# A change to a kernel

A Trainium2 kernel in raw Bass. Each change is traced through the code before it is run; then its result is given, and at the end why.

## The inputs

The reference program's inputs, by name, type and shape:

~~~text
x: float32 [16, 112, 256]
ctx_1024: float32 [16, 375, 256]
mask_Bx1xSxS2_ff1: float32 [16, 1, 112, 375]
g_xattn: float32 [2]
g_ffn: float32 [2]
L0_xattn_Wq: float32 [256, 1024]
L0_xattn_Wk: float32 [256, 1024]
L0_xattn_Wv: float32 [256, 1024]
L0_xattn_Wo: float32 [1024, 256]
L0_xattn_bo: float32 [256]
L0_ffn_w_gate: float32 [768, 256]
L0_ffn_w_up: float32 [768, 256]
L0_ffn_w_down: float32 [256, 768]
L1_xattn_wq_w: float32 [256, 256]
L1_xattn_wq_b: float32 [256]
L1_xattn_wk_w: float32 [256, 256]
L1_xattn_wk_b: float32 [256]
L1_xattn_wv_w: float32 [256, 256]
L1_xattn_wv_b: float32 [256]
L1_xattn_wo_w: float32 [256, 256]
L1_xattn_wo_b: float32 [256]
L1_ffn_norm_weight: float32 [256]
L1_ffn_router_w: float32 [8, 256]
L1_ffn_sw1: float32 [256, 1024]
L1_ffn_sb1: float32 [1024]
L1_ffn_sw2: float32 [1024, 256]
L1_ffn_sb2: float32 [256]
L1_ffn_ew1: float32 [8, 256, 1024]
L1_ffn_eb1: float32 [8, 1024]
L1_ffn_ew2: float32 [8, 1024, 256]
L1_ffn_eb2: float32 [8, 256]
~~~

## The kernel

This version passes the check below. Parts that the changes do not touch are left out, as marked.

~~~python
import concourse.bass as bass
from concourse import mybir
from contextlib import ExitStack
F32 = mybir.dt.float32
F16 = mybir.dt.float16
U32 = mybir.dt.uint32
I32 = mybir.dt.int32
I16, U16 = mybir.dt.int16, mybir.dt.uint16
ALU = mybir.AluOpType
ACT = mybir.ActivationFunctionType
AX = mybir.AxisListType
B, S, D, NC = 16, 112, 256, 375
# ... lines 13 to 23 left out
E = 8
# ... lines 25 to 59 left out
def clear_semaphores(nc):
    used = sorted(nc.released_uncleared_semaphores)
# ... lines 62 to 83 left out
def norm_phase(nc, tag, x_res, ident32, xh, xl, n_out=None, rms_w=None, quant=None, weights=((), 0), start=None,
               quantiser=None):
    with ExitStack() as ctx:
# ... lines 87 to 191 left out
        def _(act):
            def split(i):
                src, hi, lo = loads[i]
                st = stage[:, i % SB, 0:hi.free_size()]
                act.wait_ge(arrived[i % SB], 16 * (i // SB + 1))
                nc.scalar.activation(st, st, ACT.Copy, scale=WS).then_inc(scaled, 1)
                act.wait_ge(scaled, i + 1)
                nc.scalar.activation(hi, st, ACT.Copy).then_inc(w_hi, 1)
            for i in range(min(2, len(loads))):
                split(i)
# ... lines 202 to 207 left out
            for i in range(2, len(loads)):
                split(i)
# ... lines 210 to 242 left out
def attention0_phase(nc, A, x_res, xh, xl, ident32, tanh_g, ctx16, start):
    SC = float(DH0) ** -0.5 / (WS * WS)
    PW = 384
    with ExitStack() as ctx:
# ... lines 247 to 301 left out
        assert len(NUMBER) == len(SEQUENCE) == B * 19
# ... lines 303 to 804 left out
def attention1_phase(nc, A, x_res, xh, xl, ident32, ident16, tanh_g, ctx16, out, kept):
# ... lines 806 to 811 left out
    with ExitStack() as ctx:
# ... lines 813 to 865 left out
        assert len(SEQUENCE) == B * 7
# ... lines 867 to 1112 left out
                nc.vector.tensor_tensor(on[:].rearrange("p (h d) -> p h d", h=H), o[:, :, 0:DH1],
                                        rinv[:].unsqueeze(2).to_broadcast([S, H, DH1]), ALU.mult).then_inc(o_ready, 1)
            dve.wait_ge(bias_ready, 1)
            dve.wait_ge(own_made, 6)
            for par in range(2):
                nc.vector.tensor_scalar(bias_q[:, par, :], bias[:, 0, :], own[:, par:par + 1], None, ALU.mult
                                        ).then_inc(bias_ready, 1)
            nc.vector.tensor_scalar(bo_g[:], bo[:], tanh_g[0:S, 1:2], None, ALU.mult).then_inc(bo_scaled, 1)
            link(nc.vector.tensor_scalar(gate[:], tanh_g[0:S, 1:2], 1.0 / (WS * WS), None, ALU.mult))
            dve.wait_ge(zeroed, CONSTS)
            for name, b in FIRST:
                low(name, b)
            for g in range(SLOTS):
                if g < G:
                    maxima(g)
                for name, b in slot_job(g):
                    low(name, b)
                if 0 <= g - 2 < G and (g - 2) % NP == NP - 1:
                    normalise((g - 2) // NP)
def moe_front_phase(nc, A, x_all, xh, xl, ident32, tanh_g, w1, w2, tile_expert, tile_b1, pick, share, target, xt32,
                    xt_in, rows, out, kept, y, stored):
    LAG, RING = 3, 4
    NW = 4 * (E + 1)
    SHARED = E - 1
    with ExitStack() as ctx:
        sb, ps, sem = make_allocators(nc, ctx)
        norm = x_all[0:S]
        where = norm[:].rearrange("p t d -> p (t d)").bitcast(F16)
        at_row = where[:, 0:2 * B * 128].rearrange("p (n r) -> p n r", r=128)
        at_tile = where[:, 2 * B * 128:2 * B * (128 + 3 * MAXT)].rearrange("p (n a m) -> p n a m", a=3, m=MAXT)
        stage = sb("m_stage", [128, LB, CH])
        stats, mv = sb("m_stats", [S, B, 6]), sb("m_mv", [S, B, 2])
        small = sb("m_small", [S, 8, B])
        nw, nws = sb("m_nw", [128, KD]), sb("m_nws", [128, KD])
        rw32, rw = sb("m_rw32", [128, KD, E]), sb("m_rw", [128, KD, 2, E], F16)
        b2 = sb("m_b2", [E + 1, 2, D], F16)
        wT = sb("m_wT", [E + 1, 2, B, S], F16)
        lg, prob = sb("m_lg", [S, B, E]), sb("m_prob", [S, B, E])
        top, idx = sb("m_top", [S, B, 8]), sb("m_idx", [S, B, 8], U32)
        idxf = sb("m_idxf", [S, B, 2])
        num_e, num_t = sb("m_num_e", [128, E]), sb("m_num_t", [128, MAXT])
        den, rden = sb("m_den", [S, B]), sb("m_rden", [S, B])
        hot = sb("m_hot", [S, 2, B, E])
        both = sb("m_both", [S, B, E], F16)
        part = sb("m_part", [S, 2, B])
        part16 = sb("m_part16", [S, 2, 2, B], F16)
        pos_tile, pos_row = sb("m_pos_tile", [S, 2, B]), sb("m_pos_row", [S, 2, B], F16)
        token, lane = sb("m_token", [S, 2, B], F16), sb("m_lane", [S, 128], F16)
        found_token, unfilled = sb("m_found_token", [128, MAXT]), sb("m_unfilled", [128, MAXT])
        tile_hot = sb("m_tile_hot", [128, MAXT, E])
        wts, tmp = sb("m_wts", [S, B, E]), sb("m_tmp", [S, B, E])
        before, ones = sb("m_before", [S, 128], F16), sb("m_ones", [S, 128], F16)
        sums = sb("m_sums", [128, 2, B, E])
        count = sb("m_count", [128, B, E])
        tiles, ends, base = sb("m_tiles", [128, E]), sb("m_ends", [128, 2, E]), sb("m_base", [128, E])
        slot, pos = sb("m_slot", [S, B, E]), sb("m_pos", [S, 2, B])
        tile_ex = sb("m_tile_ex", [128, MAXT])
        digit, packed = sb("m_digit", [1, MAXT]), sb("m_packed", [1, NPACK])
        b1 = sb("m_b1", [128, E + 1, HC1])
        bsel = sb("m_bsel", [128, MAXT, E])[:]
        reach = bsel[:, :, 0:E - 1]
        gate = sb("m_gate", [S, 1])
        h32 = sb("m_h32", [128, 2, GW])
        hh, hl = sb("m_hh", [128, RING, GW], F16), sb("m_hl", [128, RING, GW], F16)
        b2_32 = y[0][0:E + 1, 0, :]
        p1 = ps("m_p1", [128, 2, 512])
        p2 = ps("m_p2", [128, TG, 512])
        px = ps("m_px", [128, 2, 512])
        names = ("consts", "small_in", "stat_chain", "var_ready", "std_ready", "scale_ready", "normed", "normed_act",
                 "nw_ready", "rw_hi", "rw_ready", "x_transposed", "x_hi", "x_lo", "logits", "summed", "exp_done",
                 "chain", "both_ready", "ranked", "wts_ready", "wt_moved", "wt_hi", "wt_lo", "b2_hi", "b2_ready",
                 "parts_ready", "rows_placed", "tiles_placed", "located", "index_ready", "rows_out",
                 "numbered", "w_hi", "w_lo", "up_done", "relu_done", "h_hi", "h_lo",
                 "down_done", "bias_chain", "added", "gate_made")
        (consts, small_in, stat_chain, var_ready, std_ready, scale_ready, normed, normed_act, nw_ready, rw_hi,
         rw_ready, x_transposed, x_hi, x_lo, logits, summed, exp_done, chain, both_ready, ranked, wts_ready,
         wt_moved, wt_hi, wt_lo, b2_hi, b2_ready, parts_ready, rows_placed, tiles_placed, located, index_ready,
         rows_out, numbered, w_hi, w_lo, up_done, relu_done,
         h_hi, h_lo, down_done, bias_chain, added, gate_made) = (sem(f"m_{n}") for n in names)
        arrived = [sem(f"m_w_in{i}") for i in range(LB)]
# ... lines 1193 to 1200 stand in the diff
            return (E if c < 4 else c // 4 - 1), c % 4
        def place(part, c):
            e, q = source(c)
            e = SHARED if e == E else e
            if q < KD:
                return w1[part][q][:, e, :]
            return w2[:, e, 4 * (q - KD):4 * (q - KD) + 4, part, :]
        def staged(c):
            e, q = source(c)
            st = stage[:, c % LB, :]
            return st if q < KD else st.rearrange("p (j n) -> p j n", n=D)
        def scale_of(c):
            e, q = source(c)
            return nws[:, q:q + 1] if q < KD else WS
        @block.sync
        def _(sp):
            sp.dma_start(nw[:], A["norm_wT"]).then_inc(small_in, 16)
            sp.dma_start(rw32[:], A["router_wT"]).then_inc(small_in, 16)
            sp.dma_start(b2_32, A["b2"]).then_inc(small_in, 16)
            sp.dma_start(b1[:], A["b1T"]).then_inc(small_in, 16)
            def store_rows(g):
                if g < NG // 2:
                    sp.wait_ge(normed, TG * (g + 1))
                else:
                    sp.wait_ge(normed_act, TG * (g + 1 - NG // 2))
                sp.dma_start(rows.rearrange("(t p) d -> p t d", p=S)[:, g * TG:(g + 1) * TG], norm[:, g * TG:(g + 1) * TG]
                             ).then_inc(rows_out, 16)
            for c in range(NW):
                if c in (3, 4):
                    store_rows(2 * (c - 3))
                    store_rows(2 * (c - 3) + 1)
                wait(sp, w_lo, c - LB + 1)
                e, q = source(c)
                sp.dma_start(stage[:, c % LB, :], A["w"][e][:, q * CH:(q + 1) * CH]).then_inc(arrived[c % LB], 16)
        @block.gpsimd
        def _(pool):
            nc.gpsimd.memset(before[:], 1.0).then_inc(numbered, 1)
            pool.wait_ge(numbered, 1)
            nc.gpsimd.affine_select(out=before[:], in_=before[:], compare_op=ALU.is_gt, fill=0.0, base=0,
                                    pattern=[[1, 128]], channel_multiplier=-1).then_inc(consts, 1)
            nc.gpsimd.memset(ones[:], 1.0).then_inc(consts, 1)
            nc.gpsimd.iota(num_e[:], pattern=[[1, E]], base=0, channel_multiplier=0,
                           allow_small_or_imprecise_dtypes=True).then_inc(consts, 1)
            nc.gpsimd.iota(num_t[:], pattern=[[1, MAXT]], base=0, channel_multiplier=0,
                           allow_small_or_imprecise_dtypes=True).then_inc(consts, 1)
            nc.gpsimd.memset(wT[:, 1], 0.0).then_inc(consts, 1)
            nc.gpsimd.memset(wT[:, 0], 1.0).then_inc(consts, 1)
            nc.gpsimd.iota(token[:], pattern=[[0, 2], [S, B]], base=1, channel_multiplier=1,
                           allow_small_or_imprecise_dtypes=True).then_inc(consts, 1)
            nc.gpsimd.iota(lane[:], pattern=[[1, 128]], base=0, channel_multiplier=0,
                           allow_small_or_imprecise_dtypes=True).then_inc(consts, 1)
            pool.wait_ge(rows_out, 16 * NG)
            def add_shared(g):
                pool.wait_ge(added, TG * (g + 1))
                nc.gpsimd.dma_start(out[g * TG:(g + 1) * TG].rearrange("t p d -> p t d"), y[g % 2], accum_op=ALU.add
                                    ).then_inc(stored[g % 2], 16)
            add_shared(0)
            pool.wait_ge(index_ready, 1)
            pool.wait_ge(located, 1)
            for i in range(XR):
                nc.gpsimd.indirect_dma_start(xt32[:, i, :], None, rows,
                                             bass.IndirectOffsetOnAxis(pick[:, i:i + 1], 0)).then_inc(xt_in[i], 16)
            for g in range(1, NG):
                add_shared(g)
            for i in range(XR):
                pool.wait_ge(xt_in[i], 16)
        @block.tensor
        def _(pe):
            def transpose(g):
                if g < 2:
                    pe.wait_ge(normed, TG * (g + 1))
                else:
                    pe.wait_ge(normed_act, TG * (g - 1))
                for k in range(KD):
                    j = g * KD + k
                    wait(pe, x_lo, j - 3)
                    for i in range(TG):
                        mm = nc.tensor.transpose(p2[:, j % 4, i * S:(i + 1) * S],
                                                 norm[:, g * TG + i, k * 128:(k + 1) * 128], ident32[0:S, 0:S])
                    mm.then_inc(x_transposed, 1)
# ... lines 1281 to 1340 left out
                        mm = nc.tensor.matmul(p2[0:S, i, 0:D], a[:, r, ii], w2[:, SHARED, j, b, :],
                                              start=(j == 0 and part == 0), stop=False)
                    if j == HC1 - 1:
                        for part, (a, b) in enumerate(((0, 0), (0, 1), (1, 0))):
                            mm = nc.tensor.matmul(p2[0:S, i, 0:D], wT[:, a, g * TG + i, :], b2[:, b], start=False,
                                                  stop=(part == 2))
                mm.then_inc(down_done, 1)
            for g in range(NG):
                transpose(g)
                if g < NG - 1:
                    up(g)
            route()
            for n in range(LAG, STEPS + LAG):
                if n < STEPS:
                    up(n)
                second(n - LAG)
                if n == RANK_AT:
                    rank()
                if n == MOVE_AT:
                    move_weights()
                if n == FIND_AT:
                    find()
        @block.scalar
        def _(act):
            def split(c):
                act.wait_ge(arrived[c % LB], 16 * (c // LB + 1))
                if c >= NW - 4 + KD:
                    act.wait_ge(down_done, STEPS)
                elif c >= NW - 4:
                    act.wait_ge(up_done, STEPS)
                nc.scalar.activation(place(0, c), staged(c), ACT.Copy, scale=scale_of(c)).then_inc(w_hi, 1)
            def high_x(g):
                for k in range(KD):
                    j = g * KD + k
                    act.wait_ge(x_transposed, j + 1)
                    nc.scalar.activation(xh[:, k, g * GW:(g + 1) * GW], p2[:, j % 4, 0:GW], ACT.Copy).then_inc(x_hi, 1)
            def hidden(n):
                j = n % HC1
                act.wait_ge(up_done, n + 1)
                wait(act, h_lo, n - 1)
                nc.scalar.activation(h32[:, n % 2, :], p1[:, n % 2, 0:GW], ACT.Relu, bias=b1[:, E, j:j + 1],
                                     scale=1.0 / WS).then_inc(relu_done, 1)
                act.wait_ge(relu_done, n + 1)
                wait(act, down_done, n - RING + 1)
                nc.scalar.activation(hh[:, n % RING, :], h32[:, n % 2, :], ACT.Copy).then_inc(h_hi, 1)
            act.wait_ge(small_in, NSMALL)
            nc.scalar.activation(nws[:], nw[:], ACT.Copy, scale=WS).then_inc(nw_ready, 1)
            act.wait_ge(nw_ready, 1)
            for k in range(KD):
                nc.scalar.activation(rw[:, k, 0, :], rw32[:, k, :], ACT.Copy, scale=nws[:, k:k + 1]).then_inc(rw_hi, 1)
            split(0)
            act.wait_ge(var_ready, 1)
            nc.scalar.activation(small[:, 1, :], small[:, 0, :], ACT.Sqrt).then_inc(std_ready, 1)
            split(1)
            act.wait_ge(var_ready, 2)
            nc.scalar.activation(small[:, 4, :], small[:, 3, :], ACT.Sqrt).then_inc(std_ready, 1)
            nc.scalar.activation(b2[:, 0], b2_32, ACT.Copy, scale=WS).then_inc(b2_hi, 1)
            act.wait_ge(scale_ready, 1)
            act.wait_ge(kept, 16 * B)
            for t in range(HALF, B):
                nc.scalar.activation(norm[:, t, 0:D], norm[:, t, 0:D], ACT.Identity, bias=small[:, 7, t:t + 1],
                                     scale=small[:, 6, t:t + 1]).then_inc(normed_act, 1)
                if t % 4 == 3:
                    high_x(t // 4 - 2)
            high_x(2)
            hidden(0)
            high_x(3)
            hidden(1)
            split(2)
            act.wait_ge(summed, 1)
            nc.scalar.activation(prob[:], lg[:], ACT.Exp, scale=-1.0 / WS).then_inc(exp_done, 1)
            hidden(2)
            split(3)
            for n in range(3, STEPS):
                hidden(n)
                for c in CHUNKS.get(n, ()):
                    split(c)
                if n == MOVE_AT:
                    act.wait_ge(consts, 8)
                    for g in range(NG):
# ... lines 1421 to 1427 stand in the diff
            def split(c):
                dve.wait_ge(w_hi, c + 1)
                nc.vector.scalar_tensor_tensor(out=place(1, c), in0=staged(c), scalar=scale_of(c), in1=place(0, c),
                                               op0=ALU.mult, op1=ALU.subtract).then_inc(w_lo, 1)
            def low_x(g):
                for k in range(KD):
                    j = g * KD + k
                    dve.wait_ge(x_hi, j + 1)
                    nc.vector.tensor_tensor(xl[:, k, g * GW:(g + 1) * GW], p2[:, j % 4, 0:GW],
                                            xh[:, k, g * GW:(g + 1) * GW], ALU.subtract).then_inc(x_lo, 1)
            def low(n):
                dve.wait_ge(h_hi, n + 1)
                nc.vector.tensor_tensor(hl[:, n % RING, :], h32[:, n % 2, :], hh[:, n % RING, :], ALU.subtract
                                        ).then_inc(h_lo, 1)
            def add(g):
                dve.wait_ge(down_done, g * HC1 + HC1)
                wait(dve, stored[g % 2], 16 * (g // 2))
                for i in range(TG):
                    nc.vector.tensor_scalar(y[g % 2][:, i, :], p2[0:S, i, 0:D], gate[:], None, ALU.mult).then_inc(added, 1)
            def move_low():
                for g in range(NG):
                    dve.wait_ge(wt_hi, g + 1)
                    nc.vector.tensor_tensor(wT[0:E, 1, g * TG:(g + 1) * TG, :].rearrange("p t s -> p (t s)"),
                                            px[0:E, g % 2, 0:GW],
                                            wT[0:E, 0, g * TG:(g + 1) * TG, :].rearrange("p t s -> p (t s)"),
                                            ALU.subtract).then_inc(wt_lo, 1)
            stat = Chain(dve, stat_chain)
            link = Chain(dve, chain)
            bias = Chain(dve, bias_chain)
            var, std, rstd, var2, std2, r2, scale, shift = (small[:, i, :] for i in range(8))
            def reciprocal_root(v, root, out_, n):
                dve.wait_ge(std_ready, n)
                stat(nc.vector.reciprocal(out_, root))
                stat(nc.vector.tensor_tensor(tmp[:, :, 0], out_, out_, ALU.mult))
                stat(nc.vector.tensor_tensor(tmp[:, :, 0], tmp[:, :, 0], v, ALU.mult))
                stat(nc.vector.tensor_scalar(tmp[:, :, 0], tmp[:, :, 0], -0.5, 1.5, ALU.mult, ALU.add))
                stat(nc.vector.tensor_tensor(out_, out_, tmp[:, :, 0], ALU.mult))
            for i in range(PACK):
                last = nc.vector.memset(digit[:, i:MAXT:PACK], float(8 ** i))
            for t in range(B):
                last = nc.vector.bn_stats(stats[:, t, :], norm[:, t, 0:D])
            stat(last)
            for t in range(B):
                last = nc.vector.bn_aggr(mv[:, t, :], stats[:, t, :])
            stat(last)
            nc.vector.tensor_scalar(var, mv[:, :, 1], 1e-5, None, ALU.add).then_inc(var_ready, 1)
            dve.wait_ge(nw_ready, 1)
            dve.wait_ge(rw_hi, KD)
            for k in range(KD):
                last = nc.vector.scalar_tensor_tensor(out=rw[:, k, 1, :], in0=rw32[:, k, :], scalar=nws[:, k:k + 1],
                                                      in1=rw[:, k, 0, :], op0=ALU.mult, op1=ALU.subtract)
            last.then_inc(rw_ready, 1)
            reciprocal_root(var, std, rstd, 1)
            stat(nc.vector.tensor_tensor(tmp[:, :, 1], rstd, rstd, ALU.mult))
            stat(nc.vector.tensor_tensor(tmp[:, :, 1], tmp[:, :, 1], mv[:, :, 1], ALU.mult))
            nc.vector.tensor_scalar(var2, tmp[:, :, 1], 1e-8, None, ALU.add).then_inc(var_ready, 1)
            dve.wait_ge(b2_hi, 1)
            nc.vector.scalar_tensor_tensor(out=b2[:, 1], in0=b2_32, scalar=WS, in1=b2[:, 0], op0=ALU.mult,
                                           op1=ALU.subtract).then_inc(b2_ready, 1)
            dve.wait_ge(var_ready, 2)
            reciprocal_root(var2, std2, r2, 2)
            stat(nc.vector.tensor_tensor(scale, rstd, r2, ALU.mult))
            nc.vector.scalar_tensor_tensor(out=shift, in0=mv[:, :, 0], scalar=-1.0, in1=scale, op0=ALU.mult,
                                           op1=ALU.mult).then_inc(scale_ready, 1)
            dve.wait_ge(kept, 16 * B)
            for t in range(HALF):
                nc.vector.tensor_scalar(norm[:, t, 0:D], norm[:, t, 0:D], mv[:, t, 0:1], small[:, 6, t:t + 1],
                                        ALU.subtract, ALU.mult).then_inc(normed, 1)
            split(0)
            low_x(0)
            split(1)
            low_x(1)
            low_x(2)
            nc.vector.tensor_scalar(gate[:], tanh_g[0:S, 3:4], 1.0 / WS, None, ALU.mult).then_inc(gate_made, 1)
            low_x(3)
            split(2)
            low(0)
            dve.wait_ge(logits, 1)
            pr = px[0:S, 0, 0:2 * B * E].rearrange("p (t a e) -> p t a e", t=B, a=2)
            link(nc.vector.tensor_copy(tmp[:], pr[:, :, 1, :]))
            nc.vector.tensor_tensor(lg[:], tmp[:], pr[:, :, 0, :], ALU.add).then_inc(summed, 1)
            low(1)
            dve.wait_ge(exp_done, 1)
            link(nc.vector.tensor_scalar(lg[:], prob[:], 1.0, None, ALU.add))
            link(nc.vector.reciprocal(prob[:], lg[:]))
            low(2)
            split(3)
            for t in range(B):
                last = nc.vector.max(top[:, t, :], prob[:, t, :])
            link(last)
            for t in range(B):
                last = nc.vector.max_index(idx[:, t, :], top[:, t, :], prob[:, t, :])
            link(last)
            low(3)
            link(nc.vector.tensor_copy(idxf[:], idx[:, :, 0:2]))
            dve.wait_ge(consts, 8)
            for i in range(2):
                nc.vector.tensor_tensor(hot[:, i], num_e[0:S].unsqueeze(1).to_broadcast([S, B, E]),
                                        idxf[:, :, i:i + 1].to_broadcast([S, B, E]), ALU.is_equal)
            link(nc.vector.tensor_tensor(den[:], top[:, :, 0], top[:, :, 1], ALU.add))
            nc.vector.tensor_tensor(both[:], hot[:, 0], hot[:, 1], ALU.add).then_inc(both_ready, 1)
            link(nc.vector.tensor_scalar(den[:], den[:], 1e-6, None, ALU.add))
            link(nc.vector.reciprocal(rden[:], den[:]))
            low(4)
            split(4)
            link(nc.vector.tensor_tensor(part[:], top[:, :, 0:2].rearrange("p t i -> p i t"),
                                         rden[:].unsqueeze(1).to_broadcast([S, 2, B]), ALU.mult))
            nc.vector.tensor_tensor(wts[:], hot[:, 0], part[:, 0].unsqueeze(2).to_broadcast([S, B, E]), ALU.mult)
            link(nc.vector.tensor_tensor(tmp[:], hot[:, 1], part[:, 1].unsqueeze(2).to_broadcast([S, B, E]),
                                         ALU.mult))
            nc.vector.tensor_tensor(wts[:], wts[:], tmp[:], ALU.add).then_inc(wts_ready, 1)
            link(nc.vector.tensor_copy(part16[:, 0], part[:]))
            link(nc.vector.tensor_tensor(part16[:, 1], part[:], part16[:, 0], ALU.subtract))
            low(5)
            dve.wait_ge(ranked, 1)
            link(nc.vector.tensor_copy(count[:], px[:, 1, B * E:2 * B * E].rearrange("p (t e) -> p t e", t=B)))
            nc.vector.tensor_copy(slot[:], px[0:S, 1, 0:B * E].rearrange("p (t e) -> p t e", t=B))
            src, turn = count[:], 0
            for step in (1, 2, 4, 8):
                dst = sums[:, turn]
                nc.vector.tensor_copy(dst[:, 0:step], src[:, 0:step])
                link(nc.vector.tensor_tensor(dst[:, step:], src[:, step:], src[:, 0:B - step], ALU.add))
                src, turn = dst, 1 - turn
            assert link.n == COUNTED + 3
            low(6)
            split(5)
            link(nc.vector.tensor_scalar(tiles[:], src[:, B - 1], 63.5, 1.0 / 128.0, ALU.add, ALU.mult))
            link(nc.vector.tensor_scalar(tiles[:], tiles[:], MAGIC, None, ALU.add))
            link(nc.vector.tensor_scalar(tiles[:], tiles[:], -MAGIC, None, ALU.add))
            run, turn = tiles[:], 0
            for step in (1, 2, 4):
                dst = ends[:, turn]
                nc.vector.tensor_copy(dst[:, 0:step], run[:, 0:step])
                link(nc.vector.tensor_tensor(dst[:, step:], run[:, step:], run[:, 0:E - step], ALU.add))
                run, turn = dst, 1 - turn
            low(7)
            nc.vector.tensor_tensor(tmp[:], src[0:S], count[0:S], ALU.subtract)
            link(nc.vector.tensor_tensor(base[:], run, tiles[:], ALU.subtract))
            link(nc.vector.tensor_tensor(slot[:], slot[:], tmp[:], ALU.add))
            link(nc.vector.scalar_tensor_tensor(out=slot[:], in0=base[0:S].unsqueeze(1).to_broadcast([S, B, E]),
                                                scalar=128.0, in1=slot[:], op0=ALU.mult, op1=ALU.add))
            low(8)
            split(6)
            move_low()
            for i in range(2):
                link(nc.vector.tensor_tensor(tmp[:], hot[:, i], slot[:], ALU.mult))
                link(nc.vector.tensor_reduce(pos[:, i], tmp[:], AX.X, ALU.add))
            link(nc.vector.tensor_scalar(pos_tile[:], pos[:], -63.5, 1.0 / 128.0, ALU.add, ALU.mult))
            link(nc.vector.tensor_scalar(pos_tile[:], pos_tile[:], MAGIC, None, ALU.add))
            link(nc.vector.tensor_scalar(pos_tile[:], pos_tile[:], -MAGIC, None, ALU.add))
            nc.vector.scalar_tensor_tensor(out=pos_row[:], in0=pos_tile[:], scalar=-128.0, in1=pos[:], op0=ALU.mult,
                                           op1=ALU.add).then_inc(parts_ready, 1)
            low(9)
            dve.wait_ge(rows_out, 16 * NG)
            dve.wait_ge(x_transposed, NG * KD)
            dve.wait_ge(parts_ready, 1)
            link(nc.vector.tensor_tensor(at_tile[:, :, 0], num_t[0:S].unsqueeze(1).to_broadcast([S, 2 * B, MAXT]),
                                         pos_tile[:].rearrange("p i t -> p (i t)").unsqueeze(2).to_broadcast(
                                             [S, 2 * B, MAXT]), ALU.is_equal))
            def place_tile(a, value):
                nc.vector.tensor_tensor(at_tile[:, :, a], at_tile[:, :, 0], value.rearrange("p i t -> p (i t)").unsqueeze(
                    2).to_broadcast([S, 2 * B, MAXT]), ALU.mult).then_inc(tiles_placed, 1)
            def place_row(i):
                nc.vector.tensor_tensor(at_row[:, i * B:(i + 1) * B, :], lane[:].unsqueeze(1).to_broadcast([S, B, 128]),
                                        pos_row[:, i, :].unsqueeze(2).to_broadcast([S, B, 128]), ALU.is_equal
                                        ).then_inc(rows_placed, 1)
            dve.wait_ge(gate_made, 1)
            for n in range(10, STEPS + LAG + 1):
                if n < STEPS:
                    low(n)
                for c in CHUNKS.get(n, ()):
                    split(c)
                if n % HC1 == LAG and n > LAG:
                    add(n // HC1 - 1)
                if n == 10:
                    place_tile(1, part16[:, 0])
                    place_tile(2, part16[:, 1])
                if n == 11:
                    place_tile(0, token[:])
                if n in (12, 13):
                    place_row(n - 12)
                if n == FIND_AT + 2:
                    bias(nc.vector.tensor_tensor(reach, num_t[:].unsqueeze(2).to_broadcast([128, MAXT, E - 1]),
                                                 run[:, 0:E - 1].unsqueeze(1).to_broadcast([128, MAXT, E - 1]),
                                                 ALU.is_ge))
                    bias(nc.vector.tensor_reduce(tile_ex[:], reach, AX.X, ALU.add))
                    bias(nc.vector.tensor_tensor(tile_hot[:], num_e[:].unsqueeze(1).to_broadcast([128, MAXT, E]),
                                                 tile_ex[:].unsqueeze(2).to_broadcast([128, MAXT, E]), ALU.is_equal))
                if n == FIND_AT + 1:
                    dve.wait_ge(located, 1)
                    bias(nc.vector.tensor_copy(found_token[:], px[:, 1, 0:MAXT]))
                    bias(nc.vector.tensor_copy(share[:], px[:, 1, MAXT:2 * MAXT]))
                    nc.vector.tensor_scalar(pick[:], found_token[:], -1.0, 0.0, ALU.add, ALU.max).then_inc(index_ready, 1)
                    bias(nc.vector.tensor_tensor(share[:], share[:], px[:, 1, 2 * MAXT:3 * MAXT], ALU.add))
                    nc.vector.tensor_scalar(share[:], share[:], tanh_g[:, 3:4], 1.0 / WS, ALU.mult, ALU.mult)
                    bias(nc.vector.tensor_scalar(unfilled[:], found_token[:], 0.0, float(T + 1), ALU.is_equal, ALU.mult))
                    nc.vector.scalar_tensor_tensor(out=target[:], in0=found_token[:], scalar=-1.0, in1=unfilled[:],
                                                   op0=ALU.add, op1=ALU.add)
                if n == FIND_AT + 3:
                    bias(nc.vector.tensor_tensor(digit[:], digit[:], tile_ex[0:1, :], ALU.mult))
                    bias(nc.vector.tensor_reduce(packed[:], digit[:].rearrange("p (a b) -> p a b", b=PACK), AX.X,
                                                 ALU.add))
                    nc.vector.tensor_copy(tile_expert[:], packed[:])
                j = n - FIND_AT - 4
                if 0 <= j < HC1:
                    bias(nc.vector.tensor_tensor(bsel, tile_hot[:],
                                                 b1[:, 0:E, j].unsqueeze(1).to_broadcast([128, MAXT, E]), ALU.mult))
                    bias(nc.vector.tensor_reduce(tile_b1[:, :, j], bsel, AX.X, ALU.add))
            for c in range(NW - 2, NW):
                split(c)
def routed_experts_phase(nc, w1, w2, tile_expert, tile_b1, pick, share, target, xt32, xt_in, rows, out, stored, ident32):
    HR, YR = 3, 3
    LAG = 2
    with ExitStack() as ctx:
        sb, ps, sem = make_allocators(nc, ctx)
        xth, xtl = sb("e_xth", [128, 2, D], F16), sb("e_xtl", [128, 2, D], F16)
        h32 = sb("e_h32", [128, 4, 512])
        hh, hl = sb("e_hh", [128, HR, FF1], F16), sb("e_hl", [128, HR, FF1], F16)
        y, half = sb("e_y", [128, YR, D]), sb("e_half", [128, 2, D])
        px = ps("e_px", [128, 2, 512])
        p1 = ps("e_p1", [128, 4, 512])
        p2 = ps("e_p2", [128, 2, 512])
        names = ("x_transposed", "x_hi", "x_lo", "up_done", "relu_done", "h_hi", "h_lo", "down_done", "half_ready",
                 "y_ready", "y_out")
        (x_transposed, x_hi, x_lo, up_done, relu_done, h_hi, h_lo, down_done, half_ready, y_ready,
         y_out) = (sem(f"e_{n}") for n in names)
# ... lines 1654 to 1863 left out
~~~

## The check

Each version is built for the chip and then run in the instruction-level simulator with its race detector on. The run must end, and the outputs must be finite and agree with the reference within bounds. A version can fail by a data race, a semaphore race, a deadlock, NaN or inf, wrong values, a read of memory that it has not written, or a refusal by the build. The simulator fills memory that was never written with NaN and refuses most reads of bytes that still belong to an earlier tile.

## Change 1, to the kernel above

~~~diff
--- before.py
+++ after.py
@@ -1193,8 +1193,10 @@
         NSMALL = 16 * 4
         STEPS = NG * HC1
         RANK_AT, MOVE_AT, FIND_AT, COUNTED = 5, 8, 14, 15
-        CHUNKS = {4: [4], 6: [5], 8: [6], STEPS: [29], STEPS + 1: [30], STEPS + 2: [31], STEPS + 3: [32, 33]}
-        CHUNKS.update({n: [n - 3] for n in range(10, STEPS)})
+        CHUNKS = {n: [n - 6] for n in range(10, 21)}
+        CHUNKS.update({n: [(3 * n) // 2 - 16 + i for i in range(1 + n % 2)] for n in range(21, STEPS)})
+        CHUNKS.update({STEPS + 2: [32], STEPS + 3: [33]})
+        assert [c for n in sorted(CHUNKS) for c in CHUNKS[n]] == list(range(4, 34))
         HALF = B // 2
         block = ctx.enter_context(nc.Block())
         def source(c):
@@ -1421,7 +1423,7 @@
                         act.wait_ge(wt_moved, g + 1)
                         nc.scalar.activation(wT[0:E, 0, g * TG:(g + 1) * TG, :].rearrange("p t s -> p (t s)"),
                                              px[0:E, g % 2, 0:GW], ACT.Copy).then_inc(wt_hi, 1)
-            for c in range(STEPS - 3, NW):
+            for c in range(NW - 4, NW):
                 split(c)
         @block.vector
         def _(dve):
~~~

### Trace

1. The diff, hunk by hunk.
   - `CHUNKS` is rebuilt with keys 10..31, `STEPS + 2` and `STEPS + 3`. Keys 4, 6 and 8 disappear, and an assert on the order is added. This table drives `split(c)` on the scalar and vector queues, so it touches `stage`, `w1`, `w2`, `arrived`, `w_hi` and `w_lo`.
   - The scalar tail becomes `for c in range(NW - 4, NW)` in place of `range(STEPS - 3, NW)`.
   - No line inside the vector block is changed.

2. Constants. `NW = 4 * (E + 1)` = 36 with `E = 8`. The old table gave chunk n-3 up to n = STEPS-1, then chunk 29, so STEPS-4 = 28 and STEPS = 32. With S = 112 and `px[0:E, g % 2, 0:GW]` inside one 512-column bank, TG = 4 and NG = 4 fit, which gives HC1 = 8.

3. Does the new table cover every chunk once?
   - n = 10..20 gives 4..14.
   - n = 21: 31-16 = 15, two entries, 15 and 16. n = 22: 17. n = 23: 18, 19.
   - n = 26: 23. n = 30: 29. n = 31: 46-16 = 30, so 30 and 31.
   - n = 34 gives 32, and n = 35 gives 33.
   
   The concatenation is 4..33, so the new assert holds.

4. Scalar queue, whole order. It runs `split(0)`, `split(1)`, `split(2)`, `split(3)`, then `for n in range(3, STEPS)` with `CHUNKS.get(n, ())`, which yields 4..31. The tail yields 32..35. Each chunk appears once, and chunks 32..35 keep their `up_done` and `down_done` waits. On this queue alone the two hunks agree.

5. Vector queue, whole order. Its loop starts at 10: `for n in range(10, STEPS + LAG + 1)`, that is 10..35, and takes chunks 4..33 from the table. Ahead of that loop the unrolled part still holds three literal calls: `low(4)` then `split(4)`, `low(6)` then `split(5)`, `low(8)` then `split(6)`. Chunks 4, 5 and 6 are therefore issued twice on this queue, first where the old keys 4, 6 and 8 matched them. Can the first `split(4)` be satisfied?

6. The vector `split(4)` begins with `dve.wait_ge(w_hi, c + 1)`, so it needs w_hi >= 5. The increment of `w_hi` comes from `nc.scalar.activation(place(0, c), ...).then_inc(w_hi, 1)`. The similar names `b2_hi`, `rw_hi` and `wt_hi` are separate semaphores. Scalar calls 0..3 bring it to 4. The fifth is now `split(4)` at n = 10, which follows `hidden(10)`.

7. Can the scalar queue reach n = 10 with the vector queue parked there? `hidden(n)` has `wait(act, h_lo, n - 1)`; the helper's body is left out, but its use fits the two slots of `h32[:, n % 2, :]`, where `hidden(n)` overwrites what `low(n - 2)` reads. `low(0)`..`low(4)` precede the vector `split(4)`, so h_lo stands at 5.
   - `hidden(5)` needs 4: met.
   - `hidden(6)` needs 5: met.
   - `hidden(7)` needs 6: this takes `low(5)`, which stands behind `split(4)` on the vector queue.
   
   The scalar queue stops in `hidden(7)` with w_hi = 4. The vector queue stops at w_hi >= 5. The Trainium skill's "Trainium Architecture — The Big Picture" gives each engine its own instruction stream, joined only by semaphores, and its PSUM page calls the ScalarE and VectorE queues strict FIFO. Neither later instruction can pass its blocked predecessor.

8. Could another engine free the pair? SP only loads `stage` and increments `arrived` or `rows_out`; it waits on `w_lo`. The pool queue increments neither `w_hi` nor `h_lo`. Lines 1281 to 1340 of the tensor queue are left out, but the printed producers of `w_hi` and `h_lo` are the scalar `split` and vector `low`. PE's extra progress only raises `up_done` or `down_done`. The cycle remains: scalar `hidden(7)` -> vector `low(5)` -> vector `split(4)` -> scalar `split(4)` at n = 10 -> scalar `hidden(7)`.

9. Is something else met earlier? Chunks 0..3 keep their old order and waits, and source 0..3 is the shared expert that `up` and `second` use first. `both_ready` is raised before vector `split(4)`, so ranking is not starved ahead of the stop. No operand, tile or shape changes, so the build has no new instruction form to refuse. The later duplicates would also raise `w_lo` past the chunk count and let SP overwrite `stage` early, but they stand at n = 10..12, beyond the stop.

10. Weighing. The circular wait is certain on every schedule and comes before the duplicate-split hazard of step 9. The scalar side was moved to the new timetable while the vector's literal `split(4)`, `split(5)` and `split(6)` stayed at the old places. The forecast is that the run hangs in this phase, with the scalar queue on `h_lo` and the vector queue on `w_hi`.

Verdict before the run: it deadlocks (chance of passing: 3 in 100).

### Result

The version deadlocked.

~~~text
DeadlockException: Deadlock detected!
simulate(): machine quiescent with 37 timeline(s) still parked — deadlock:
  core 0 I-23504: parked on SemWait { wait: SyncWait { sync_type: semaphore, id: 108, ant_name: Some("m_w_lo"), wait_mode: sem_ge_imm, wait_value: Some(5), wait_reg: None }, receive_overhead_ns: 0 }
  core 0 I-23575: parked on SemWait { wait: SyncWait { sync_type: semaphore, id: 138, ant_name: Some("m_added"), wait_mode: sem_ge_imm, wait_value: Some(4), wait_reg: None }, receive_overhead_ns: 8 }
  core 0 I-23847: parked on SemWait { wait: SyncWait { sync_type: semaphore, id: 141, ant_name: Some("m_h_lo"), wait_mode: sem_ge_imm, wait_value: Some(6), wait_reg: None }, receive_overhead_ns: 29 }
  core 0 I-24612: parked on SemWait { wait: SyncWait { sync_type: semaphore, id: 141, ant_name: Some("m_h_lo"), wait_mode: sem_ge_imm, wait_value: Some(6), wait_reg: None }, receive_overhead_ns: 8 }
~~~

## Trying a fix

Steps 5 to 8 found it: one of the two parked `m_h_lo` waits for 6 is `hidden(7)`, behind which the fifth `w_hi` increment stands. The vector's literal `split(4)`, `split(5)` and `split(6)` must all go, since `CHUNKS` now issues them at n = 10, 11 and 12.

~~~diff
--- before.py
+++ after.py
@@ -1532,5 +1532,4 @@
             link(nc.vector.reciprocal(rden[:], den[:]))
             low(4)
-            split(4)
             link(nc.vector.tensor_tensor(part[:], top[:, :, 0:2].rearrange("p t i -> p i t"),
                                          rden[:].unsqueeze(1).to_broadcast([S, 2, B]), ALU.mult))
@@ -1553,5 +1552,4 @@
             assert link.n == COUNTED + 3
             low(6)
-            split(5)
             link(nc.vector.tensor_scalar(tiles[:], src[:, B - 1], 63.5, 1.0 / 128.0, ALU.add, ALU.mult))
             link(nc.vector.tensor_scalar(tiles[:], tiles[:], MAGIC, None, ALU.add))
@@ -1570,5 +1568,4 @@
                                                 scalar=128.0, in1=slot[:], op0=ALU.mult, op1=ALU.add))
             low(8)
-            split(6)
             move_low()
             for i in range(2):
~~~

The vector queue now splits 0..3, 4..33 from the table and 34, 35 at the end, once each and in the scalar queue's order. `low(5)` no longer waits for a fifth `w_hi`. The `link` count is unchanged by the removed calls, so `COUNTED` holds. The remaining risk is a left-out wait on `w_lo` or a race in the later, denser chunks; nothing printed points to one. Chance of passing: 92 in 100.

The patched version passed the check.

The run confirms that each chunk split once on the vector queue ends the hang, and that the left-out waits tolerate the new order; it was not run on a chip. The three removals were not tested singly. The patch cures the fault and gives up none of the change.

## Why change 1 failed

An item that one queue waits for must stand, on the queue that supplies it, before anything that needs the first queue's later work; this follows from the code's waits and from the strict FIFO that the skill page gives these queues. In the passing kernel the old keys 4, 6 and 8 put the scalar splits right after `hidden(4)`, `hidden(6)` and `hidden(8)`. By the same count `split(5)` alone would stop the scalar queue at `hidden(9)` at the latest, and `split(6)` alone at `hidden(11)` at the latest (not run). A chip would hang as well.

The trace in hindsight. The forecast of a deadlock was right. Steps 5 to 7 decided it, and their recounted numbers hold. Step 8 is false in "SP only loads `stage` and increments `arrived` or `rows_out`": SP also loads `nw`, `rw32`, `b2_32` and `b1`, increments `small_in`, and waits on `normed` and `normed_act` besides `w_lo`. It is also false in "PE's extra progress only raises `up_done` or `down_done`": the tensor queue also increments `x_transposed`, and it calls `route()`, `rank()`, `move_weights()` and `find()`, whose bodies are left out. The cycle is untouched by either, since `w_hi` and `h_lo` are raised by the printed scalar `split` and vector `low`. Step 7 rested on the left-out body of `wait`, and step 8 on the left-out tensor lines; the message bears out the `h_lo` value. The printed part of the message names neither the queues nor a `w_hi` wait; the vector queue's place at `split(4)` follows from the code, and the parked waits for 6 on `h_lo` and for 5 on `w_lo` fit it. The duplicate splits named in step 9 would come after the stop, and the patched version does not have them.

To carry over. When a shared schedule table moves work on two queues, look for literal calls of the same items outside the table's loop on each queue. Then compare each wait, also one whose line did not move, with the count that the other queue can reach without the work that stands behind that wait.
